# A change to a kernel

A Trainium2 kernel in raw Bass. Each change is traced through the code before it is run; then its result is given, and at the end why.

## The kernel

This version passes the check below. Parts that the changes do not touch are left out, as marked.

~~~python
import numpy as np
from contextlib import ExitStack
import concourse.bass as bass
from concourse import mybir
F32 = mybir.dt.float32
F32R = mybir.dt.float32r
BF16 = mybir.dt.bfloat16
I32 = mybir.dt.int32
U32 = mybir.dt.uint32
ALU = mybir.AluOpType
ACT = mybir.ActivationFunctionType
AX = mybir.AxisListType
P = 128
D = 512
H = 4
C = D // H
KC = D // P
F = 32
FS = 3 * F + 2
NE = 8
SLOPE = 0.2
# ... lines 22 to 28 left out
TAIL = 9
WARM = 6
LEAD = 7
R = 18
OWN, SRC = 0, 1
XR = 8
# ... lines 35 to 41 stand in the diff
GX = 9
OR = 6
FY = 8
RT = 5
VR = 12
def pipeline(n, steps):
    for k in range(-max(a for _, a in steps), n):
        for step, ahead in steps:
            if 0 <= k + ahead < n:
                step(k + ahead)
def need(eng, sem, value):
    if value > 0:
        eng.wait_ge(sem, value)
def chunks(ap):
    return ap.rearrange("p (c n) -> p c n", c=KC)
def heads(ap):
    return ap.rearrange("p (h c) -> p h c", h=H)
def bcast(row):
    return row.rearrange("(a d) -> a d", a=1).to_broadcast([P, row.shape[0]])
def as_row(row):
    return row.rearrange("(a d) -> a d", a=1)
# ... lines 63 to 70 left out
def group(nc, c, name, products, **rings):
    s = {p: c.enter_context(nc.semaphore(f"{name}_{p}")) for p in products.split()}
    for p, n in rings.items():
        s[p] = [c.enter_context(nc.semaphore(f"{name}_{p}{u}")) for u in range(n)]
    c.callback(lambda: clear(nc, [q for v in s.values() for q in (v if type(v) is list else [v])]))
    return s
def build(nc, x, xT, xT_rest, src, dst, w, out):
    N, E = x.shape[0], src.shape[0]
    n_tiles = -(-N // P)
    n_full, n_rest = divmod(N, P)
    e_full, e_rest = divmod(E, P)
    e_tiles = e_full + (e_rest > 0)
    T = e_tiles
    W = T + len(group_sizes(T))
# ... lines 85 to 91 stand in the diff
    nT_table = nc.dram_tensor("nT_table", [-(-n_tiles // GT), P, KC, GT * P], F32, kind="Internal")
    with ctx:
        g = dict(N=N, E=E, n_tiles=n_tiles, n_full=n_full, n_rest=n_rest, e_full=e_full, e_rest=e_rest, e_tiles=e_tiles, T=T,
                 w=w, x=x, xT=xT, xT_rest=xT_rest, src=src, dst=dst, rows=rows, touched=touched, ordered=ordered, trails=trails,
                 out=out, nT_table=nT_table)
        g["ident"] = sb("ident", [P, P])
# ... lines 98 to 100 left out
        g["whi"], g["wlo"] = sb("whi", [P, KC, D], F32R), sb("wlo", [P, KC, D], F32R)
        g["node_slot"] = sb("node_slot", [P, n_tiles], I32)
        g["gathered"] = [ctx.enter_context(nc.semaphore(f"gathered{u}")) for u in range(R)]
        g["gathered_before"] = [0] * R
# ... lines 105 to 107 left out
        g["banks"] = [ctx.enter_context(nc.psum_tensor(f"bank{i}", [P, D], F32)) for i in range(8)]
        gnn = ExitStack()
        def sb(name, shape, dt=F32):
            return gnn.enter_context(nc.sbuf_tensor(name, shape, dt))
        g["wr"] = sb("wr", [P, KC, D])
        g["att"] = [sb(f"v_att{l}", [P, D]) for l in range(2)]
        g["shift"] = [sb(f"v_shift{l}", [P, D]) for l in range(2)]
# ... lines 115 to 133 left out
        with ExitStack() as c:
            def sb(name, shape, dt=F32):
                return c.enter_context(nc.sbuf_tensor(name, shape, dt))
# ... lines 137 to 146 left out
def transform_first(nc, g):
    N, E, T, w = g["N"], g["E"], g["T"], g["w"]
    n_tiles, n_full, n_rest = g["n_tiles"], g["n_full"], g["n_rest"]
# ... lines 150 to 153 left out
    A = n_tiles
    psL, psH = banks[0:3], [banks[3][:, 0:A], banks[3][:, 256:256 + A]]
# ... lines 156 to 163 left out
    def size(t):
        return P if t < n_full else n_rest
# ... lines 166 to 169 left out
    with ExitStack() as c:
        def sb(name, shape, dt=F32):
            return c.enter_context(nc.sbuf_tensor(name, shape, dt))
# ... lines 173 to 176 left out
        row = sb("t0_row", [P, DR, 2, D])
# ... lines 178 to 187 left out
        before = sb("before", [P, P])
# ... lines 189 to 201 left out
        s = group(nc, c, "t0", "wl_loaded w_mean w_centred w_high w_low wr_loaded vectors_loaded att_loaded edges_loaded "
# ... lines 203 to 205 left out
                  loaded=XR, loaded_T=TR, stored=DR)
        block = c.enter_context(nc.Block(no_gpsimd_drain=True))
        @block.sync
        def _(sp):
            sp.dma_start(wl[:, :, :], weight_view(w["Wl0"])).then_inc(s["wl_loaded"], 16)
            def load(t):
                r, u = size(t), t % XR
                need(sp, s["normed"], t - XR + 1)
                sp.dma_start(xin[0:r, u, :], x[t * P:t * P + r, :]).then_inc(s["loaded"][u], 16)
# ... lines 215 to 221 left out
            def store(t):
                r, u = size(t), t % DR
                sp.wait_ge(s["normed"], t + 1)
                sp.wait_ge(s["left"], t + 1)
                sp.dma_start(table[t * P:t * P + r, :, :], row[0:r, u, :, :]).then_inc(s["stored"][u], 16)
            pipeline(n_tiles, [(load, 9), (load_T, 8), (store, 0)])
            for u in range(DR):
                sp.wait_ge(s["stored"][u], 16 * len(range(u, n_tiles, DR)))
        @block.gpsimd
        def _(pool):
            pool.memset(ident[:, :], 1.0).then_inc(s["zeroed"], 1)
            pool.memset(earlier[:, :], 1.0).then_inc(s["zeroed"], 1)
            pool.memset(before[:, :], 1.0).then_inc(s["zeroed"], 1)
            pool.memset(src_i[:, :], 0).then_inc(s["zeroed"], 1)
            pool.memset(dst_i[:, :], N).then_inc(s["zeroed"], 1)
# ... lines 237 to 239 left out
            pool.memset(pad[:, 0:P * T - E, 0:1], N).then_inc(s["zeroed"], 1)
# ... lines 241 to 270 left out
        def _(act):
# ... lines 272 to 279 left out
            act.dma_start(g["shift"][0][:, :], bcast(w["bl0"])).then_inc(s["vectors_loaded"], 16)
            act.dma_start(add_bias[:, :], bcast(w["bias0"])).then_inc(s["vectors_loaded"], 16)
            act.wait_ge(s["w_centred"], 1)
            act.copy(whi[:, :, :], wl[:, :, :]).then_inc(s["w_high"], 1)
            act.dma_start(g["wr"][:, :, :], weight_view(w["Wr0"])).then_inc(s["wr_loaded"], 16)
            for l in range(2):
                act.dma_start(g["att"][l][:, :], bcast(w[f"att{l}"])).then_inc(s["att_loaded"], 16)
            def root(t):
                r, m = size(t), mv[0:size(t), t % MR, :]
                act.wait_ge(s["aggregated"], t + 1)
                act.activation(m[:, 1:2], m[:, 1:2], ACT.Sqrt, bias=eps[0:r, :]).then_inc(s["scale"], 1)
# ... lines 291 to 296 left out
            def high(t):
# ... lines 298 to 300 left out
                act.copy(hi[:, b, :, 0:r], xTin[:, t % TR, :, 0:r]).then_inc(s["high"], 1)
# ... lines 302 to 309 left out
            act.wait_ge(s["wr_loaded"], 16)
            act.wait_ge(s["att_loaded"], 32)
        @block.vector
        def _(dve):
            linked = 0
            def link(ins):
                nonlocal linked
                linked += 1
                ins.then_inc(s["chain"], 1)
                dve.wait_ge(s["chain"], linked)
# ... lines 320 to 335 left out
            dve.wait_ge(s["vectors_loaded"], 32)
            link(dve.tensor_tensor(g["shift"][0][:, :], g["shift"][0][:, :], add_bias[:, :], ALU.add))
# ... lines 338 to 342 left out
            def measure(t):
                r, u, b = size(t), t % XR, t % 2
                dve.wait_ge(s["loaded"][u], 16 * (t // XR + 1))
# ... lines 346 to 349 left out
            def invert(t):
                m = mv[0:size(t), t % MR, :]
                dve.wait_ge(s["scale"], t + 1)
# ... lines 353 to 355 left out
            def low(t):
                r, b = size(t), t % 2
                dve.wait_ge(s["high"], t + 1)
                need(dve, s["multiplied"], t - 1)
                dve.tensor_tensor(lo[:, b, :, 0:r], xTin[:, t % TR, :, 0:r], hi[:, t % 3, :, 0:r].bitcast(F32),
                                  ALU.subtract).then_inc(s["low"], 1)
            def left(t):
                r, u, m = size(t), t % DR, mv[0:size(t), t % MR, :]
                dve.wait_ge(s["multiplied"], t + 1)
                need(dve, s["stored"][u], 16 * (t // DR))
                dve.scalar_tensor_tensor(row[0:r, u, 1, :], psL[t % 3][0:r, :], m[:, 1:2], g["shift"][0][0:r, :],
                                         ALU.mult, ALU.add).then_inc(s["left"], 1)
            def one_hots(t):
                if t < hist_tiles:
# ... lines 370 to 372 left out
                    dve.tensor_tensor(of_hi[:, a:b, :], count[:, 0:A].unsqueeze(1).to_broadcast([P, b - a, A]),
                                      hi_f[:, a:b].unsqueeze(2).to_broadcast([P, b - a, A]), ALU.is_equal).then_inc(s["one_hots"], 1)
# ... lines 375 to 408 left out
            def derive(t):
# ... lines 410 to 420 left out
                dve.tensor_copy(tail[:, :], dest[:, T:T + 1].to_broadcast([P, P])).then_inc(s["tail_spread"], 1)
# ... lines 422 to 426 left out
                a, at = 0, 0
                for n in group_sizes(T):
# ... lines 429 to 431 left out
                    a, at = a + H * (n + 1), at + n
# ... lines 433 to 447 left out
        def _(pe):
# ... lines 449 to 454 left out
            def multiply(t):
                r, ps = size(t), psL[t % 3]
                pe.wait_ge(s["low"], t + 1)
                need(pe, s["left"], t - 2)
                multiply_split(pe, ps[0:r, :], hi[:, t % 3, :, 0:r], lo[:, t % 2, :, 0:r], whi, wlo).then_inc(s["multiplied"], 1)
# ... lines 460 to 469 left out
            def offset_sums(t):
                if t == OFFSETS:
                    pe.wait_ge(s["hist_copied"], 1)
                    for n in range(2):
                        pe.matmul(psO[:, 0:A], before[:, :], hist[:, n, :], start=(n == 0), stop=(n == 1))
# ... lines 475 to 494 left out
                if t == DERIVE:
                    pe.wait_ge(s["tail_spread"], 1)
                    pe.transpose(psO[:, 0:P], tail[:, :], ident[:, :]).then_inc(s["tail_row"], 1)
            pipeline(n_tiles, [(digits_across, 6), (look_up, 4), (multiply, 2), (histogram, 0), (offset_sums, 0), (tails_across, 0)])
def edge_signals(nc, c, layer):
# ... lines 500 to 508 stand in the diff
    same_w, gap_w = g["same_w"], g["gap_w"]
    ident, banks, whi, wlo = g["ident"], g["banks"], g["whi"], g["wlo"]
    psT, psR, psW, psA, psN = banks[0:2], banks[2:4], banks[4], banks[5], banks[5:8]
    halves = table[:, :, :].rearrange("n a d -> (n a) d")
    whole = table[:, :, :].rearrange("n a d -> n (a d)")
    places = touched[:, :].rearrange("(p t) d -> p t d", p=P)
    following = "Wl1" if layer == 0 else "gfc1T"
# ... lines 516 to 520 left out
    def span(i):
        a = H * (first[i] + i)
        return a, a + H * (sizes[i] + 1)
    def columns(buf, i):
        a, b = span(i)
        return heads(buf[:, a:b])
    def columns2(buf, i):
        a, b = span(i)
        return buf[:, :, a:b].rearrange("p a (h n) -> p a h n", h=H)
# ... lines 530 to 552 left out
        if t - WR < near:
            need(eng, s["summed"], t - WR + 1)
        else:
            eng.wait_ge(s["near_added"], t - WR - near + 1)
    def due(k, at):
        return [t for t in range(T) if at[t] == k]
# ... lines 559 to 565 stand in the diff
        acc = sb("acc", [P, AR, D])
        root_bias = sb("root_bias", [33, D], F32R)
        lg = sb("lg", [P, 2, H * W])
        top, total = sb("top", [P, H * W]), sb("total", [P, H * W])
        peak, inv = (sb(k, [P, H * (top_size + 1)]) for k in ("peak", "inv"))
        picked2 = sb("picked2", [P, 2, H])
        trail = sb("trail", [P, 2, H])
        best, gain, sums, scale4 = (sb(k, [P, H]) for k in ("best", "gain", "sums", "scale4"))
        raw = w1[:, 0:KC, :]
        brow = w2[0:33, 0:2, :]
        first_row, joined = w1[:, 0, :], w1[:, 1, :]
        others = z[:, 0, :, :].rearrange("p a d -> p (a d)").rearrange("p (q b h) -> p q b h", q=P, b=2)
        share, weigh_s = heads(z[:, 1, 0, :]), heads(z[:, 1, 1, :])
        share_T = heads(z[:, 2, 0, :])
        picked = nT[:, :, :, :].rearrange("p b c n -> p (b c n)")[:, 0:2 * H * T].rearrange("p (a h t) -> p a h t", a=2, h=H)
        got, got0 = g["gathered"], list(g["gathered_before"])
        w_added, w0 = g["w_added"], [layer * 16 * len(range(2 * u, T - TAIL, WR)) for u in range(WR // 2)]
        for t in range(T):
            g["gathered_before"][t % R] += 32
        late = [t for t in range(T) if sum_at[t] >= T]
        @block.sync
        def _(sp):
            for q in (0, 32):
                sp.dma_start(brow[q:q + 1, 0, :], as_row(w[f"br{layer}"])).then_inc(s["b_loaded"], 16)
                sp.dma_start(brow[q:q + 1, 1, :], as_row(w[f"bias{layer}"])).then_inc(s["b_loaded"], 16)
            sp.dma_start(raw, weight_view(w[following])).then_inc(s["w_loaded"], 16)
            def store(t):
                u = t % AR
                sp.wait_ge(s["summed"], t + 1)
                sp.dma_start(places[:, t, :], acc[:, u, :]).then_inc(s["stored"][u], 16)
# ... lines 596 to 605 left out
        def _(pool):
            def gather(t):
                u = t % R
                need(pool, s["weighted"], t - R + 1)
                pool.indirect_dma_start(ring[:, u, 0:2, :].rearrange("p a d -> p (a d)"), None, whole,
                                        bass.IndirectOffsetOnAxis(g["dst_row"][:, t:t + 1].bitcast(U32), 0)).then_inc(got[u], 16)
                pool.indirect_dma_start(ring[:, u, 2, :], None, halves,
                                        bass.IndirectOffsetOnAxis(g["src_row"][:, t:t + 1].bitcast(U32), 0)).then_inc(got[u], 16)
            def add_own(t):
                if t % 2 == 0 or t >= near:
                    return
                b = (t - 1) % WR
# ... lines 618 to 623 stand in the diff
            for k in range(-LEAD, steps):
                if 0 <= k + 1 < T:
                    product_own(k + 1)
                for t in due(k, added_at):
                    add_own(t)
                if 0 <= k + LEAD < T:
                    gather(k + LEAD)
            pool.wait_ge(s["cleared"], 1)
            for u in range(AR):
                pool.wait_ge(s["stored"][u], 16 * len(range(u, T, AR)))
# ... lines 634 to 639 left out
            pool.wait_ge(g["join_stored"], 16 * (layer + 1))
        @block.scalar
        def _(act):
# ... lines 643 to 648 left out
            def exps(t):
# ... lines 650 to 654 left out
                act.activation(lg[:, :, a:b], lg[:, :, a:b], ACT.Exp).then_inc(s["exps"], 1)
            def weigh(t):
                i, u, b = group_of[t], t % R, t % WR
                act.wait_ge(s["shares"], i + 1)
# ... lines 659 to 673 left out
            act.activation(share, share, ACT.Exp).then_inc(s["share_exps"], 1)
            act.activation(gain[:, :], gain[:, :], ACT.Exp).then_inc(s["share_exps"], 1)
            act.wait_ge(s["share_T"], 1)
            act.copy(share_T, heads(psW[:, :])).then_inc(s["share_copied"], 1)
        @block.vector
        def _(dve):
            linked = 0
            def link(ins):
                nonlocal linked
                linked += 1
                ins.then_inc(s["chain"], 1)
                dve.wait_ge(s["chain"], linked)
# ... lines 686 to 693 left out
            dve.tensor_tensor(root_bias[32:33, :], brow[32:33, 0, :], root_bias[32:33, :].bitcast(F32),
                              ALU.subtract).then_inc(s["ready"], 1)
            dve.wait_ge(s["w_high"], 1)
            dve.tensor_tensor(wlo[:, :, :], raw, whi[:, :, :].bitcast(F32), ALU.subtract).then_inc(s["w_low"], 1)
            def pair_sums(t):
                u, b = t % R, t % ZR
# ... lines 700 to 719 stand in the diff
                if not is_last(t):
                    return
                i = group_of[t]
                at, n = first[i], sizes[i]
# ... lines 724 to 729 stand in the diff
                                       ALU.add))
                link(dve.tensor_tensor(m, lg[:, OWN, a:b], lg[:, SRC, a:b], ALU.max))
                link(dve.tensor_tensor_scan(m, gap_w[:, a:b], m, -BIG, ALU.add, ALU.max))
                link(dve.tensor_tensor_scan(back(top, a, b), back(gap_w, a + 1, b + 1), m[:, ::-1], -BIG, ALU.add, ALU.max))
                dve.tensor_tensor(lg[:, :, a:b], lg[:, :, a:b], top[:, a:b].unsqueeze(1).to_broadcast([P, 2, b - a]),
                                  ALU.subtract).then_inc(s["bottom"], 1)
            def sums_up(t):
# ... lines 737 to 741 left out
                carry = columns2(lg, i)[:, SRC, :, 0]
                dve.wait_ge(s["exps"], i + 1)
                if i:
                    link(dve.tensor_tensor(carry, carry, columns(total, i - 1)[:, :, sizes[i - 1]], ALU.mult))
                link(dve.tensor_tensor(q, lg[:, OWN, a:b], lg[:, SRC, a:b], ALU.add))
                link(dve.tensor_tensor_scan(total[:, a:b], same_w[:, a:b], q, 0.0, ALU.mult, ALU.add))
                link(dve.tensor_tensor_scan(v[:, ::-1], back(gap_w, a + 1, b + 1), back(total, a, b), -BIG, ALU.add, ALU.max))
                link(dve.reciprocal(v, v))
                dve.tensor_tensor(lg[:, :, a:b], lg[:, :, a:b], v.unsqueeze(1).to_broadcast([P, 2, b - a]),
                                  ALU.mult).then_inc(s["shares"], 1)
            def weigh_too(t):
                i, u, b = group_of[t], t % R, t % WR
# ... lines 754 to 761 stand in the diff
                    dve.wait_ge(w_added[b // 2], w0[b // 2] + 16 * (t // WR + 1))
                    added = w1[:, b, :]
                else:
                    dve.wait_ge(s["near_added"], t - near + 1)
                    added = psN[t % 3][:, :]
                need(dve, s["stored"][t % AR], 16 * (t // AR))
                if t == 0:
                    dve.tensor_copy(acc[:, 0, :], added).then_inc(s["summed"], 1)
                elif group_of[t] == group_of[t - 1]:
                    dve.wait_ge(s["summed"], t)
                    dve.scalar_tensor_tensor(acc[:, t % AR, :], acc[:, (t - 1) % AR, :], same[:, t:t + 1], added,
                                             ALU.mult, ALU.add).then_inc(s["summed"], 1)
                else:
                    carried = columns2(lg, group_of[t])[:, SRC, :, 0]
                    dve.wait_ge(s["summed"], t)
                    for h in range(H):
                        last = dve.scalar_tensor_tensor(acc[:, t % AR, h * C:(h + 1) * C], acc[:, (t - 1) % AR, h * C:(h + 1) * C],
# ... lines 779 to 790 left out
            for k in range(-3, T):
# ... lines 792 to 797 left out
                if k == T - 1:
                    dve.wait_ge(s["shares"], NC)
# ... lines 800 to 822 left out
            dve.tensor_tensor(share, share, best[:, :].unsqueeze(2).to_broadcast([P, H, P]), ALU.subtract).then_inc(s["share_in"], 1)
# ... lines 824 to 832 left out
            dve.wait_ge(g["row_fetched"], 16 * (layer + 1))
# ... lines 834 to 843 left out
        def _(pe):
            def transposes(t):
                u = t % R
                pe.wait_ge(got[u], got0[u] + 32 * (t // R + 1))
# ... lines 848 to 851 left out
            def roots(t):
# ... lines 853 to 859 left out
                pe.matmul(psR[b][:, :], bias_ones[:, :], root_bias[:, :], start=False, stop=True).then_inc(s["root"], 1)
            def add_near(t):
                b = t % WR
                pe.wait_ge(s["weighted"], t + 1 - helped_to(t))
                need(pe, s["weighted_too"], helped_to(t))
                if t >= near + 3:
                    pe.wait_ge(s["summed"], t - 2)
                pe.matmul(psN[t % 3][:, :], ident[:, :], w1[:, b, :], start=True, stop=False)
                pe.matmul(psN[t % 3][:, :], ident[:, :], w2[:, b, :], start=False, stop=True).then_inc(s["near_added"], 1)
            pipeline(T, [(transposes, 5), (roots, 4)])
# ... lines 870 to 872 left out
            for h in range(H):
# ... lines 874 to 877 left out
            for h in range(H):
                last = pe.matmul(psA[:, h * C:(h + 1) * C], share_T[:, h, :], acc[:, (T - 1) % AR, h * C:(h + 1) * C],
# ... lines 880 to 883 left out
    while sum(sizes) < T - sum(LAST):
        sizes.append(min(G, T - sum(LAST) - sum(sizes)))
    return sizes + list(LAST)
def fetch_over(pool, g, layer, to, t, r, sem):
    pool.indirect_dma_start(to, None, g["touched"][layer][:, :],
# ... lines 889 to 895 stand in the diff
    n_tiles, n_full, n_rest = g["n_tiles"], g["n_full"], g["n_rest"]
    before, table = g["rows"][0], g["rows"][1]
    ident, whi, wlo, banks = g["ident"], g["whi"], g["wlo"], g["banks"]
    psT, psL = banks[0:3], banks[3:6]
    def size(t):
        return P if t < n_full else n_rest
    with ExitStack() as c:
        def sb(name, shape, dt=F32):
            return c.enter_context(nc.sbuf_tensor(name, shape, dt))
        add_bias = sb("add_bias1", [P, D])
# ... lines 906 to 912 stand in the diff
        @block.sync
        def _(sp):
            def load(t):
                r, u = size(t), t % VR
                need(sp, s["features"], t - VR + 1)
# ... lines 918 to 924 stand in the diff
                sp.wait_ge(s["stored"][u], 16 * len(range(u, n_tiles, VR)))
        @block.gpsimd
        def _(pool):
            def fetch(t):
# ... lines 929 to 950 stand in the diff
            shift = g["shift"][1]
# ... lines 952 to 967 stand in the diff
                dve.wait_ge(s["high"], t + 1)
                need(dve, s["multiplied"], t - 1)
                dve.tensor_tensor(lo[:, b, :, 0:r], chunks(psT[t % 3][:, :])[:, :, 0:r], hi[:, t % 3, :, 0:r].bitcast(F32),
                                  ALU.subtract).then_inc(s["low"], 1)
# ... lines 972 to 979 stand in the diff
                r, b = size(t), t % 3
                pe.wait_ge(s["features"], t + 1)
                need(pe, s["low"], t - 2)
                for cc in range(KC):
                    last = pe.transpose(psT[b][:, cc * P:cc * P + r], row[0:r, t % VR, 0, cc * P:(cc + 1) * P], ident[0:r, 0:r])
                last.then_inc(s["transposed"], 1)
            def multiply(t):
                r, ps = size(t), psL[t % 3]
                pe.wait_ge(s["low"], t + 1)
                need(pe, s["left"], t - 2)
                multiply_split(pe, ps[0:r, :], hi[:, t % 3, :, 0:r], lo[:, t % 2, :, 0:r], whi, wlo).then_inc(s["multiplied"], 1)
            pipeline(n_tiles, [(transposes, 5), (multiply, 2)])
# ... lines 992 to 997 left out
def gate_signals(nc, c):
    return group(nc, c, "g", "b_loaded x1 stats aggregated scale inverted offset normed transposed high low multiplied units "
              "summed weights_set norms_loaded norm_merged norms shifted", loaded=GX, stored=OR, stored_T=2)
def gate(nc, g, inputs, s, block):
    N, w, x = g["N"], g["w"], g["x"]
    n_tiles, n_full, n_rest = g["n_tiles"], g["n_full"], g["n_rest"]
    before, out, nT_table = g["rows"][1], g["out"], g["nT_table"]
# ... lines 1005 to 1007 left out
    def size(t):
        return P if t < n_full else n_rest
    def width(q):
        return min(N - q * GT * P, GT * P)
    with ExitStack() as c:
        def sb(name, shape, dt=F32):
            return c.enter_context(nc.sbuf_tensor(name, shape, dt))
        unit_bias = sb("g_unit_bias", [P, KC])
        freed = g["turned"][:, :, :, :].rearrange("p u c n -> p (u c n)")
        xin, vin = (freed[:, k * GX * D:(k + 1) * GX * D].rearrange("p (u d) -> p u d", u=GX) for k in range(2))
        x1 = sb("g_x1", [P, XR, D])
        nrm = sb("g_nrm", [P, 2, D])
        shifted = sb("g_shifted", [P, OR, D])
# ... lines 1021 to 1026 left out
        unit_sums = sb("g_unit_sums", [P, KC, groups])
        replaced, replaced0 = g["gathered"], list(g["gathered_before"])
        for t in range(n_tiles):
            g["gathered_before"][t % GX] += 16
        @block.sync
        def _(sp):
# ... lines 1033 to 1039 stand in the diff
                sp.wait_ge(s["shifted"], t + 1)
                sp.dma_start(out[t * P:t * P + r, :], shifted[0:r, u, :]).then_inc(s["stored"][u], 16)
            def store_T(t):
                q, last = divmod(t, GT)
                if last == GT - 1 or t == n_tiles - 1:
                    n = width(q)
                    sp.wait_ge(s["high"], t + 1)
                    sp.dma_start(nT_table[q, :, :, 0:n], nT[:, q % 2, :, 0:n]).then_inc(s["stored_T"][q % 2], 16)
            pipeline(n_tiles, [(load, 14), (store, 1), (store_T, 3)])
            inputs["load"](sp)
        @block.gpsimd
        def _(pool):
            def fetch(t):
                r, u = size(t), t % GX
                pool.wait_ge(s["loaded"][u], 32 * (t // GX + 1))
                fetch_over(pool, g, 1, vin[0:r, u, :], t, r, replaced[u])
            pipeline(n_tiles, [(fetch, 0)])
        @block.scalar
        def _(act):
            act.dma_start(unit_bias[:, :], w["gfc1_b"]).then_inc(s["b_loaded"], 16)
            for rows in inputs["norm_rows"]:
                act.dma_start(rows[0][0:1, :], as_row(w[rows[1]])).then_inc(s["norms_loaded"], 16)
                act.dma_start(rows[0][1:NE + 1, :], w["tv_" + rows[1]]).then_inc(s["norms_loaded"], 16)
# ... lines 1063 to 1065 left out
            def root(t):
                r, m = size(t), mv[0:size(t), t % MR, :]
                act.wait_ge(s["aggregated"], t + 1)
                act.activation(m[:, 1:2], m[:, 1:2], ACT.Sqrt, bias=eps[0:r, :]).then_inc(s["scale"], 1)
# ... lines 1070 to 1076 left out
            def high(t):
# ... lines 1078 to 1080 left out
                at = (t % GT) * P
                act.copy(hi[:, q % 3, :, at:at + r], chunks(psT[b][:, :])[:, :, 0:r])
                need(act, s["stored_T"][q % 2], 16 * (q // 2))
                act.copy(nT[:, q % 2, :, at:at + r], chunks(psT[b][:, :])[:, :, 0:r]).then_inc(s["high"], 1)
            def relu(t):
                q, cc = divmod(t, GT)
                m, n = q * KC + cc, width(q)
                act.wait_ge(s["multiplied"], m + 1)
# ... lines 1089 to 1097 left out
        def _(dve):
            def residual(t):
                r, u = size(t), t % GX
                dve.wait_ge(replaced[u], replaced0[u] + 16 * (t // GX + 1))
                need(dve, s["normed"], t - XR + 1)
                dve.tensor_tensor(x1[0:r, t % XR, :], xin[0:r, u, :], vin[0:r, u, :], ALU.add).then_inc(s["x1"], 1)
# ... lines 1104 to 1110 left out
            def invert(t):
                r, m = size(t), mv[0:size(t), t % MR, :]
                dve.wait_ge(s["scale"], t + 1)
# ... lines 1114 to 1116 left out
            def shift(t):
                r, u = size(t), t % OR
                need(dve, s["stored"][u], 16 * (t // OR))
                dve.tensor_tensor(shifted[0:r, u, :], x1[0:r, t % XR, :], g["ln_b"][0:r, :], ALU.add).then_inc(s["shifted"], 1)
            def low(t):
                r, b, q = size(t), t % 3, t // GT
                dve.wait_ge(s["high"], t + 1)
                at = (t % GT) * P
                dve.tensor_tensor(lo[:, q % 3, :, at:at + r], chunks(psT[b][:, :])[:, :, 0:r],
                                  hi[:, q % 3, :, at:at + r].bitcast(F32), ALU.subtract).then_inc(s["low"], 1)
# ... lines 1127 to 1135 left out
            dve.tensor_reduce(g["unit_sum"][:, :], unit_sums[:, :, :], AX.X, ALU.add).then_inc(s["summed"], 1)
        @block.tensor
        def _(pe):
# ... lines 1139 to 1148 left out
            def multiply(t):
                q, cc = divmod(t, GT)
                m, n, b, cols = q * KC + cc, width(q), q % 3, slice(cc * P, (cc + 1) * P)
                pe.wait_ge(s["low"], min(q * GT + GT, n_tiles))
# ... lines 1153 to 1157 left out
                last.then_inc(s["multiplied"], 1)
            pe.wait_ge(s["weights_set"], 2)
            pe.wait_ge(s["norms_loaded"], 64)
            for n, rows in enumerate(inputs["norm_rows"]):
                need(pe, s["norms"], n)
                pe.matmul(psN[:, :], norm_weights[:, :], rows[0][:, :], start=True, stop=True).then_inc(s["norm_merged"], 1)
# ... lines 1164 to 1167 left out
def merge_inputs(nc, c, signals, w, g):
    w1m, b1m = g["w1m"], g["b1m"]
    def sb(name, shape):
        return c.enter_context(nc.sbuf_tensor(name, shape, F32))
# ... lines 1172 to 1178 left out
    high = c.enter_context(nc.sbuf_tensor("w2_high", [FS, D], F32R))
# ... lines 1180 to 1182 left out
    loaded = signals["loaded"]
    loads = KC + 3 + 4 * 3 + 2 * 2
    def load(sp):
        for cc in range(KC):
            sp.dma_start(tv1[:, cc, :, :], w["tv_W1T"][cc * P:(cc + 1) * P, :, :]).then_inc(loaded, 16)
        sp.dma_start(w1m[:, :, 0, :], w["W1T"].rearrange("(c p) f -> p c f", p=P)).then_inc(loaded, 16)
        for q in range(0, 3 * F, F):
            sp.dma_start(tv2[q:q + F, :, :], w["tv_W2T"]).then_inc(loaded, 16)
            sp.dma_start(w2m[q:q + F, :], w["W2T"]).then_inc(loaded, 16)
            sp.dma_start(tvb1[q:q + F, :], w["tv_b1T"]).then_inc(loaded, 16)
            sp.dma_start(b1m[q:q + F, :], w["b1"].rearrange("(f a) -> f a", a=1)).then_inc(loaded, 16)
        for q in (3 * F, 3 * F + 1):
            sp.dma_start(tv2[q:q + 1, :, :], w["tv_b2"].rearrange("(a e) d -> a e d", a=1)).then_inc(loaded, 16)
            sp.dma_start(w2m[q:q + 1, :], w["b2"].rearrange("(a d) -> a d", a=1)).then_inc(loaded, 16)
        sp.dma_start(gfc2T[:, :, :], w["gfc2T"].rearrange("(c p) e -> p c e", p=P)).then_inc(loaded, 16)
        sp.dma_start(gfc2b[:, :], bcast(w["gfc2_b"])).then_inc(loaded, 16)
    return dict(tv1=tv1, w2m=w2m, tv2=tv2, tvb1=tvb1, gfc2T=gfc2T, gfc2b=gfc2b, norm_rows=norm_rows, load=load,
                high=high, is_low=is_low, gv=gv, spread=spread, b1_gain=b1_gain, b1_terms=b1_terms,
                loaded=loaded, all_loaded=16 * loads)
def merge_signals(nc, c):
    return group(nc, c, "m", "loaded spread product gated chain flags first_ready second_ready")
def merge(nc, g, inputs, s, gating, block):
    banks, unit_sum, n_nodes = g["banks"], g["unit_sum"], g["N"]
    tv1, w2m, tv2, tvb1, gfc2T, gfc2b, loaded, all_loaded = (inputs[k] for k in (
        "tv1", "w2m", "tv2", "tvb1", "gfc2T", "gfc2b", "loaded", "all_loaded"))
    high, is_low, spread, gv, b1_gain, b1_terms = (inputs[k] for k in ("high", "is_low", "spread", "gv", "b1_gain", "b1_terms"))
# ... lines 1209 to 1219 left out
    def _(pe):
        pe.wait_ge(loaded, all_loaded)
# ... lines 1222 to 1225 left out
        last.then_inc(s["product"], 1)
    @block.vector
    def _(dve):
        n = 0
        def link(ins):
            nonlocal n
            n += 1
            ins.then_inc(s["chain"], 1)
            dve.wait_ge(s["chain"], n)
# ... lines 1235 to 1237 left out
        dve.wait_ge(loaded, all_loaded)
        dve.wait_ge(s["product"], 1)
# ... lines 1240 to 1255 left out
def ffn(nc, out, g, s, merging, gating, block):
    N, nT_table = g["N"], g["nT_table"]
    n_tiles, n_full, n_rest = g["n_tiles"], g["n_full"], g["n_rest"]
# ... lines 1259 to 1263 left out
    def size(t):
        return P if t < n_full else n_rest
# ... lines 1266 to 1270 left out
    with ExitStack() as c:
        def sb(name, shape):
            return c.enter_context(nc.sbuf_tensor("f_" + name, shape, F32))
# ... lines 1274 to 1294 left out
        def _(pool):
# ... lines 1296 to 1299 left out
            for u in range(OR):
                pool.wait_ge(gating["stored"][u], 16 * len(range(u, n_tiles, OR)))
# ... lines 1302 to 1305 left out
        def _(dve):
            def low_units(t):
                def step(q):
                    n, b, low = width(q), q % 2, slice(F, 2 * F)
                    dve.wait_ge(s["units"], q + 1)
                    dve.tensor_scalar(full[low, b, 0:n], psH[b][low, 0:n], b1m[low, 0:1], 0.0, ALU.add, ALU.max).then_inc(s["full"], 1)
# ... lines 1312 to 1322 left out
            def invert(t):
                m = mv[0:size(t), t % MR, :]
                dve.wait_ge(s["scale"], t + 1)
# ... lines 1326 to 1328 left out
            def scale(t):
# ... lines 1330 to 1334 left out
        def _(act):
            def units(t):
                def step(q):
# ... lines 1338 to 1340 left out
                    act.activation(hidden[0:3 * F, b, 0:n], psH[b][0:3 * F, 0:n], ACT.Relu, bias=b1m[:, 0:1]).then_inc(s["units"], 1)
                group_at(t, step)
            def root(t):
                r, m = size(t), mv[0:size(t), t % MR, :]
                act.wait_ge(s["aggregated"], t + 1)
                act.activation(m[:, 1:2], m[:, 1:2], ACT.Sqrt, bias=eps[0:r, :]).then_inc(s["scale"], 1)
            def centre(t):
# ... lines 1348 to 1351 left out
                act.activation(y[0:r, u, :], psO[t % FO][0:r, :], ACT.Identity, scale=m[:, 1:2], bias=m[:, 0:1]).then_inc(s["centred"], 1)
            act.wait_ge(merging["first_ready"], 2)
            for u in range(OR):
                act.wait_ge(gating["stored"][u], 16 * len(range(u, n_tiles, OR)))
            pipeline(n_tiles, [(centre, 3), (root, 5), (units, 11)])
        @block.tensor
        def _(pe):
# ... lines 1359 to 1368 left out
            def second(t):
                r, q, at, ps = size(t), t // GT, (t % GT) * P, psO[t % FO]
# ... lines 1371 to 1415 left out
~~~

## The check

Each version is built for the chip and then run in the instruction-level simulator with its race detector on. The run must end, and the outputs must be finite and agree with the reference within bounds. A version can fail by a data race, a semaphore race, a deadlock, NaN or inf, wrong values, a read of memory that it has not written, or a refusal by the build. The simulator fills memory that was never written with NaN and refuses most reads of bytes that still belong to an earlier tile.

## Change 1, to the kernel above

~~~diff
--- before.py
+++ after.py
@@ -35,7 +35,8 @@
 TR = 4
 DR = 5
 MR = 8
-AR = 6
+AR = (6, 5)
+SPLIT = (False, True)
 WR = 6
 ZR = 3
 GT = 4
@@ -85,7 +86,7 @@
     ctx = ExitStack()
     def sb(name, shape, dt=F32):
         return ctx.enter_context(nc.sbuf_tensor(name, shape, dt))
-    rows = [nc.dram_tensor(f"rows{l}", [N, 2, D], F32, kind="Internal") for l in range(2)]
+    rows = [nc.dram_tensor(f"rows{l}", [N, 2, D + H * l], F32, kind="Internal") for l in range(2)]
     touched = [nc.dram_tensor(f"touched{l}", [P * T, D], F32, kind="Internal") for l in range(2)]
     ordered = nc.dram_tensor("ordered", [P * T + T, 2], I32, kind="Internal")
     trails = [nc.dram_tensor(f"trails{l}", [P, 2 * H], F32, kind="Internal") for l in range(2)]
@@ -500,9 +501,12 @@
     return group(nc, c, f"e{layer}", "w_loaded w_high w_low b_loaded chain ready transposed featT root z leaky product product_own logit "
               "bottom exps shares weighted weighted_too near_added summed trail_set trail_stored others_loaded "
               "share_exps share_sums share_in share_T share_copied shared joined cleared",
-              stored=AR)
+              stored=AR[layer])
+def globals_of(layer):
+    return AR[layer], SPLIT[layer]
 def edge_pass(nc, layer, g, s, block):
-    T, w = g["T"], g["w"]
+    T, w, AR, split = g["T"], g["w"], globals_of(layer)[0], globals_of(layer)[1]
+    DX = D + H * split
     table, touched, trails = g["rows"][layer], g["touched"][layer], g["trails"][layer]
     att, wr, bias_ones = g["att"][layer], g["wr"], g["bias_ones"]
     same, gap, start_gap, first_end = (g[k] for k in ("same", "gap", "start_gap", "first_end"))
@@ -559,7 +563,7 @@
     with ExitStack() as c:
         def sb(name, shape, dt=F32):
             return c.enter_context(nc.sbuf_tensor(f"{name}_e{layer}", shape, dt))
-        ring = sb("ring", [P, R, 3, D])
+        ring = sb("ring", [P, R, 3, DX])
         nT = sb("nT", [P, 2, KC, P])
         z = sb("z", [P, ZR, 2, D])
         w1, w2 = sb("w1", [P, WR, D]), sb("w2", [P, WR, D])
@@ -618,6 +622,8 @@
                 pool.wait_ge(s["weighted"], t + 1)
                 pool.dma_start(w1[:, b:b + 2, :], w2[:, b:b + 2, :], accum_op=ALU.add).then_inc(w_added[b // 2], 16)
             def product_own(t):
+                if split:
+                    return
                 b = t % ZR
                 pool.wait_ge(s["leaky"], t + 1)
                 pool.tensor_tensor(z[:, b, 0, :], z[:, b, 0, :], att[:, :], ALU.mult).then_inc(s["product_own"], 1)
@@ -700,20 +706,29 @@
                 dve.wait_ge(got[u], got0[u] + 32 * (t // R + 1))
                 dve.wait_ge(s["root"], t + 1)
                 need(dve, s["logit"], t - ZR + 1)
-                dve.tensor_tensor(z[:, b, :, :], psR[t % 2][:, :].unsqueeze(1).to_broadcast([P, 2, D]), ring[:, u, 1:3, :],
+                dve.tensor_tensor(z[:, b, :, :], psR[t % 2][:, :].unsqueeze(1).to_broadcast([P, 2, D]), ring[:, u, 1:3, 0:D],
                                   ALU.add).then_inc(s["z"], 1)
             def leaky(t):
                 b = t % ZR
                 dve.wait_ge(s["z"], t + 1)
+                if split:
+                    dve.scalar_tensor_tensor(z[:, b, :, :], z[:, b, :, :], 0.0, att[:, :].unsqueeze(1).to_broadcast([P, 2, D]),
+                                             ALU.max, ALU.mult).then_inc(s["leaky"], 1)
+                    return
                 dve.scalar_tensor_tensor(z[:, b, :, :], z[:, b, :, :], SLOPE, z[:, b, :, :], ALU.mult, ALU.max).then_inc(s["leaky"], 1)
             def product(t):
+                if split:
+                    return
                 b = t % ZR
                 dve.wait_ge(s["leaky"], t + 1)
                 dve.tensor_tensor(z[:, b, 1, :], z[:, b, 1, :], att[:, :], ALU.mult).then_inc(s["product"], 1)
             def logits(t):
                 b, i = t % ZR, group_of[t]
-                dve.wait_ge(s["product"], t + 1)
-                dve.wait_ge(s["product_own"], t + 1)
+                if split:
+                    dve.wait_ge(s["leaky"], t + 1)
+                else:
+                    dve.wait_ge(s["product"], t + 1)
+                    dve.wait_ge(s["product_own"], t + 1)
                 dve.tensor_reduce(columns2(lg, i)[:, :, :, t - first[i] + 1], z[:, b, :, :].rearrange("p a (h c) -> p a h c", h=H), AX.X,
                                   ALU.add).then_inc(s["logit"], 1)
             def peaks(t):
@@ -724,6 +739,10 @@
                 a, b = span(i)
                 l, m = columns2(lg, i), peak[:, 0:b - a]
                 dve.wait_ge(s["logit"], t + 1)
+                if split:
+                    u = at % R
+                    link(dve.tensor_tensor(l[:, :, :, 1:], l[:, :, :, 1:],
+                                           ring[:, u:u + n, 1:3, D:DX].rearrange("p n a h -> p a h n"), ALU.add))
                 if i:
                     dve.tensor_scalar(l[:, SRC, :, 0], columns(top, i - 1)[:, :, sizes[i - 1]], gap[:, at:at + 1], None, ALU.add)
                 link(dve.tensor_tensor(l[:, OWN, :, 1:], l[:, OWN, :, 1:], start_gap[:, at:at + n].unsqueeze(1).to_broadcast([P, H, n]),
@@ -754,8 +773,8 @@
                 shares = columns2(lg, i)[:, :, :, t - first[i] + 1].unsqueeze(3).to_broadcast([P, 2, H, C])
                 dve.wait_ge(s["shares"], i + 1)
                 need_weights_free(dve, t)
-                dve.tensor_tensor(heads(w1[:, b, :]), heads(ring[:, u, 2, :]), shares[:, SRC, :, :], ALU.mult)
-                dve.tensor_tensor(heads(w2[:, b, :]), heads(ring[:, u, 1, :]), shares[:, OWN, :, :], ALU.mult).then_inc(s["weighted_too"], 1)
+                dve.tensor_tensor(heads(w1[:, b, :]), heads(ring[:, u, 2, 0:D]), shares[:, SRC, :, :], ALU.mult)
+                dve.tensor_tensor(heads(w2[:, b, :]), heads(ring[:, u, 1, 0:D]), shares[:, OWN, :, :], ALU.mult).then_inc(s["weighted_too"], 1)
             def accumulate(t):
                 b = t % WR
                 if t < near:
@@ -889,7 +908,7 @@
                             bass.IndirectOffsetOnAxis(g["node_slot"][0:r, t:t + 1].bitcast(U32), 0),
                             bounds_check=P * g["T"] - 1, oob_is_err=False).then_inc(sem, 16)
 def second_signals(nc, c):
-    return group(nc, c, "t1", "vectors_loaded shifted wr_loaded negative exps features transposed high low multiplied left",
+    return group(nc, c, "t1", "vectors_loaded shifted wr_loaded negative exps features transposed high low multiplied left attended left_att",
               loaded=VR, stored=VR)
 def transform_second(nc, g, s, block):
     N, w = g["N"], g["w"]
@@ -906,7 +925,9 @@
         vin = sb("vin", [P, VR, D])
         mn = sb("mn", [P, 4, D])
         hi, lo = sb("t1_hi", [P, 3, KC, P], F32R), sb("t1_lo", [P, 2, KC, P], F32R)
-        row = sb("t1_row", [P, VR, 2, D])
+        row = sb("t1_row", [P, VR, 2, D + H])
+        att_low = sb("t1_att_low", [P, D])
+        by_att = sb("t1_by_att", [P, 2, D])
         replaced, replaced0 = g["gathered"], list(g["gathered_before"])
         for t in range(n_tiles):
             g["gathered_before"][t % VR] += 16
@@ -918,7 +939,7 @@
                 sp.dma_start(vin[0:r, u, :], before[t * P:t * P + r, 1, :]).then_inc(s["loaded"][u], 16)
             def store(t):
                 r, u = size(t), t % VR
-                sp.wait_ge(s["left"], t + 1)
+                sp.wait_ge(s["left_att"], t + 1)
                 sp.dma_start(table[t * P:t * P + r, :, :], row[0:r, u, :, :]).then_inc(s["stored"][u], 16)
             pipeline(n_tiles, [(load, 11), (store, 0)])
             for u in range(VR):
@@ -929,22 +950,32 @@
                 r, u = size(t), t % VR
                 pool.wait_ge(s["loaded"][u], 16 * (t // VR + 1))
                 fetch_over(pool, g, 0, vin[0:r, u, :], t, r, replaced[u])
-            pipeline(n_tiles, [(fetch, 0)])
+            def attend(t):
+                r, b = size(t), t % 2
+                pool.wait_ge(s["left"], t + 1)
+                need(pool, s["left_att"], t - 1)
+                pool.tensor_tensor(by_att[0:r, b, :], row[0:r, t % VR, 1, 0:D], att_low[0:r, :], ALU.mult).then_inc(s["attended"], 1)
+            pipeline(n_tiles, [(fetch, 8), (attend, 0)])
         @block.scalar
         def _(act):
             act.dma_start(g["shift"][1][:, :], bcast(w["bl1"])).then_inc(s["vectors_loaded"], 16)
             act.dma_start(add_bias[:, :], bcast(w["bias1"])).then_inc(s["vectors_loaded"], 16)
             act.dma_start(g["wr"][:, :, :], weight_view(w["Wr1"])).then_inc(s["wr_loaded"], 16)
+            def negative(t):
+                r, u, b = size(t), t % VR, t % 4
+                act.wait_ge(replaced[u], replaced0[u] + 16 * (t // VR + 1))
+                need(act, s["features"], t - 3)
+                act.activation(mn[0:r, b, :], vin[0:r, u, :], ACT.Relu, scale=-1.0).then_inc(s["negative"], 1)
             def exps(t):
                 r, b = size(t), t % 4
                 act.wait_ge(s["negative"], t + 1)
-                act.activation(mn[0:r, b, :], mn[0:r, b, :], ACT.Exp).then_inc(s["exps"], 1)
+                act.activation(mn[0:r, b, :], mn[0:r, b, :], ACT.Exp, scale=-1.0).then_inc(s["exps"], 1)
             def high(t):
                 r, b = size(t), t % 3
                 act.wait_ge(s["transposed"], t + 1)
                 need(act, s["multiplied"], t - 2)
                 act.copy(hi[:, b, :, 0:r], chunks(psT[b][:, :])[:, :, 0:r]).then_inc(s["high"], 1)
-            pipeline(n_tiles, [(high, 4), (exps, 7)])
+            pipeline(n_tiles, [(high, 4), (exps, 7), (negative, 8)])
             act.wait_ge(s["wr_loaded"], 16)
         @block.vector
         def _(dve):
@@ -952,16 +983,15 @@
             dve.wait_ge(s["vectors_loaded"], 32)
             dve.tensor_tensor(shift[:, :], shift[:, :], add_bias[:, :], ALU.add).then_inc(s["shifted"], 1)
             dve.wait_ge(s["shifted"], 1)
-            def negative(t):
-                r, u, b = size(t), t % VR, t % 4
-                dve.wait_ge(replaced[u], replaced0[u] + 16 * (t // VR + 1))
-                need(dve, s["features"], t - 3)
-                dve.tensor_scalar(mn[0:r, b, :], vin[0:r, u, :], 0.0, None, ALU.min).then_inc(s["negative"], 1)
+            dve.tensor_scalar(att_low[:, :], g["att"][1][:, :], SLOPE, None, ALU.mult).then_inc(s["shifted"], 1)
+            dve.wait_ge(s["shifted"], 2)
+            dve.tensor_scalar(g["att"][1][:, :], g["att"][1][:, :], 1.0 - SLOPE, None, ALU.mult).then_inc(s["shifted"], 1)
             def features(t):
                 r, u, b = size(t), t % VR, t % 4
                 dve.wait_ge(s["exps"], t + 1)
+                dve.wait_ge(replaced[u], replaced0[u] + 16 * (t // VR + 1))
                 need(dve, s["stored"][u], 16 * (t // VR))
-                dve.scalar_tensor_tensor(row[0:r, u, 0, :], mn[0:r, b, :], -1.0, vin[0:r, u, :], ALU.add,
+                dve.scalar_tensor_tensor(row[0:r, u, 0, 0:D], mn[0:r, b, :], -1.0, vin[0:r, u, :], ALU.add,
                                          ALU.max).then_inc(s["features"], 1)
             def low(t):
                 r, b = size(t), t % 2
@@ -972,8 +1002,13 @@
             def left(t):
                 r, u = size(t), t % VR
                 dve.wait_ge(s["multiplied"], t + 1)
-                dve.tensor_tensor(row[0:r, u, 1, :], psL[t % 3][0:r, :], shift[0:r, :], ALU.add).then_inc(s["left"], 1)
-            pipeline(n_tiles, [(low, 3), (features, 6), (left, 1), (negative, 8)])
+                dve.tensor_tensor(row[0:r, u, 1, 0:D], psL[t % 3][0:r, :], shift[0:r, :], ALU.add).then_inc(s["left"], 1)
+            def left_att(t):
+                r, u = size(t), t % VR
+                dve.wait_ge(s["attended"], t + 1)
+                dve.tensor_reduce(row[0:r, u, 1, D:], by_att[0:r, t % 2, :].rearrange("p (h c) -> p h c", h=H), AX.X,
+                                  ALU.add).then_inc(s["left_att"], 1)
+            pipeline(n_tiles, [(low, 5), (features, 8), (left, 3), (left_att, 1)])
         @block.tensor
         def _(pe):
             def transposes(t):
@@ -1033,7 +1068,7 @@
             def load(t):
                 r, u = size(t), t % GX
                 need(sp, s["x1"], t - GX + 1)
-                sp.dma_start(vin[0:r, u, :], before[t * P:t * P + r, 1, :]).then_inc(s["loaded"][u], 16)
+                sp.dma_start(vin[0:r, u, :], before[t * P:t * P + r, 1, 0:D]).then_inc(s["loaded"][u], 16)
                 sp.dma_start(xin[0:r, u, :], x[t * P:t * P + r, :]).then_inc(s["loaded"][u], 16)
             def store(t):
                 r, u = size(t), t % OR
~~~

### Trace

1. Hunks in order.
- `AR` becomes `(6, 5)`; `SPLIT = (False, True)`.
- `rows[l]` in DRAM becomes `[N, 2, D + H * l]`: 512 wide for layer 0, 516 for layer 1.
- `edge_signals` takes `stored=AR[layer]`; `edge_pass` gets local `AR`, `split`, `DX`.
- `ring` becomes `[P, R, 3, DX]`.
- `product_own` and `product` return early when split.
- `pair_sums` and `weigh_too` slice `ring` with `0:D`; `leaky` gets a max/mult form; `logits` takes `leaky`.
- `peaks` adds `ring[:, u:u + n, 1:3, D:DX]` into `lg`.
- `second_signals` gains `attended`, `left_att`.
- `row` in `transform_second` becomes `[P, VR, 2, 516]`; new `att_low`, `by_att`.
- `store` now depends on `left_att`.
- Pool gains `attend`, pipeline `(fetch, 8), (attend, 0)`.
- `negative` moves from DVE to ACT as Relu with scale -1; `exps` gets scale -1.
- DVE scales `att_low` and `g["att"][1]`; `features`, `left` write `0:D`; new `left_att`; new offsets `(low, 5), (features, 8), (left, 3), (left_att, 1)`.
- `gate` loads `before[..., 1, 0:D]`.

2. Layer 0 shapes. `DX = 512 + 4 * False = 512`, `AR = 6`, `rows[0]` is `[N, 2, 512]`. The load `before[t * P:t * P + r, 1, :]` in `transform_second` reads `rows[0]`, 512 wide into `vin[0:r, u, :]` of 512. Layer 0 is the old program.

3. SBUF space. `ring` grows by 18 × 3 × 4 × 4 = 864 bytes in layer 1; `acc` shrinks by one slot, 2048 bytes. In `transform_second`: `row` grows 12 × 2 × 16 = 384 bytes, `att_low` 2048, `by_att` 4096, in all 6528 bytes. The other allocations alive there are left out, so the total cannot be formed.

4. Arithmetic. Relu(-v) = -min(v, 0), and Exp with scale -1 gives exp(min(v, 0)), as before. Leaky splits as 0.2 z + 0.8 max(z, 0). The second term is the new `leaky` with `att` scaled by `1.0 - SLOPE`. The first term, summed per head, has a part from the gathered row (`left_att`) and a part from `psR`. The `psR` part is dropped; it is broadcast over both OWN and SRC and belongs to the destination node, so it is constant inside one softmax segment and cancels. No value error follows from the printed lines.

5. New pipelines, deadlock question. DVE order per k: low(k+5), features(k+8), left(k+3), left_att(k+1). k=-8: features(0) needs `exps` 1. ACT: negative(0) at k=-8 needs `replaced[0]`, given by fetch(0) on Pool at k=-8; exps(0) at k=-7. k=-5: low(0) needs `high` 1, from `transposed` 1, from `features` 1, issued. PE per k: transposes(k+5), multiply(k+2); transposes(t) needs low(t-3), multiply(t) needs low(t) and left(t-3). On PE, multiply(t) sits behind transposes(t+3), which needs features(t+3) and low(t). On DVE left(t) at k=t-3 follows features(t+5), so features(t+3) is out already. features(t+5) needs exps(t+5), at ACT k=t-2, behind high(t+2), which needs transposes(t+2) and multiply(t-1), both ahead of multiply(t) on PE and fed by earlier DVE steps. low(t+2) at k=t-3 needs high(t+2) and `multiplied` t+1, that is multiply(t), which needs low(t) and left(t-3), issued. No cycle there.

6. Pool against DVE. left_att(t) at DVE k=t-1 needs attend(t), at Pool k=t, behind fetch(t+8). fetch(t+8) needs load(t+8), at SP k=t-3, behind store(t-4), which needs left_att(t-4); load(t+8) needs features(t-4). All earlier. features(t) needs `stored[u]` of tile t-12: t=12 at DVE k=4, store(0) needs left_att(0) at k=-1. The chain runs.

7. `by_att` slots. attend(t) writes slot t % 2 after `need(pool, s["left_att"], t - 1)`, which covers left_att(t-2), the last reader of that slot. left_att reads after `attended` t+1. Closed on both sides.

8. `att_low`. Written on DVE before any `left`, with `dve.wait_ge(s["shifted"], 2)` behind it; Pool reads it only after `left` ≥ 1. Ordered through DVE. The rescale of `g["att"][1]` follows the same `shifted` 2, so the read for `att_low` is finished first. Its reader is in the next phase; the phase boundary lines are left out.

9. `mn` and `vin`. negative(t) writes slot t % 4 after `features` t-3, covering features(t-4); exps(t-4) on ACT lies before that features. exps takes `negative` t+1. `vin` reload needs features(t-12), which follows exps and negative of that tile. `replaced[u]` gets 16 per use, and the next fetch is gated through load, so the counts are unambiguous.

10. Who writes `row` of shape `[P, 12, 2, 516]`? The three writers: `features` writes `row[0:r, u, 0, 0:D]`, `left` writes `row[0:r, u, 1, 0:D]`, `left_att` writes `row[0:r, u, 1, D:]`. Columns 512..515 of half 0, `row[0:r, u, 0, D:]`, have no writer, and no memset follows `sb("t1_row", ...)`; the diff prints the allocations through `replaced, replaced0` without one. The store reads `row[0:r, u, :, :]`, both halves at the full 516 columns. At t=0, u=0, it reads elements 512..515 of each partition's slot, 16 bytes that this tensor never wrote. `t1_row` is allocated in the stack of `transform_second`, after `transform_first` and the layer 0 edge pass released their tensors (`ring`, `z`, `w1`, `w2`, `acc`), so these bytes most likely still belong to an earlier tile. The simulator refuses such a read. This happens at store(0) on every schedule.

11. If the bytes were merely fresh. The store would still be a read of memory that it has not written; were such reads let through, NaN would go to `rows[1][:, 0, 512:516]`, then by the gather of `whole` into `ring[:, u, 0, 512:516]`. `peaks` reads only `1:3`, so the printed lines never compute with it. `transposes` reads half 0 in lines that are left out.

12. Edge pass, layer 1. Gather rows are 1032 and 516 elements, matching `ring[:, u, 0:2, :]` and `ring[:, u, 2, :]`. `ring[:, u:u + n, ...]` needs `at % 18 + n ≤ 18`; `G` and `LAST` are left out, so the bound cannot be checked. The operand has partition plus three dims after the rearrange, like `l`. The read of `ring` in `peaks` precedes `shares`, hence `weighted`, which gates the next gather. The ACT `weigh` reads of `ring` are left out and untouched by the diff; a full-width read there would misfit at 516. The new `leaky` uses a broadcast `att` as second tensor with three dims; the Trainium skill does not say that this is refused. `acc` with 5 slots keeps the `stored[t % AR]` rule and the ring size matches `AR[layer]`.

13. Weighing. The one fault that the printed lines show on every schedule is the store of `row[0:r, u, :, :]` reading the four unwritten columns of half 0, met at tile 0 of `transform_second`, before anything in the layer 1 edge pass runs. A refusal by the build for space, the ring slice or an unseen shape is possible and would come earlier, but rests on lines left out. The forecast is a read of unwritten or stale memory.

Verdict before the run: it reads memory that it has not written, or goes out of bounds (chance of passing: 17 in 100).

### Result

The version read memory that it had not written, or went out of bounds.

~~~text
RuntimeError: Attempt to read data for sbuf tensor t1_row (id: 95) accessed memory that's potentially conflicting with
  - ring_e0 (line 565, 
~~~

## Trying a fix

Step 10 found it: `t1_row` in the message is `row`, whose half 0 has no writer for columns 512 to 515. The store reads them over stale `ring_e0` bytes (its line 565; the rest is cut). One fill of every slot serves all stores and keeps the gathered rows whole.

~~~diff
--- before.py
+++ after.py
@@ -984,4 +984,5 @@
             dve.tensor_tensor(shift[:, :], shift[:, :], add_bias[:, :], ALU.add).then_inc(s["shifted"], 1)
             dve.wait_ge(s["shifted"], 1)
+            dve.memset(row[:, :, 0, D:], 0.0)
             dve.tensor_scalar(att_low[:, :], g["att"][1][:, :], SLOPE, None, ALU.mult).then_inc(s["shifted"], 1)
             dve.wait_ge(s["shifted"], 2)
~~~

The fill precedes the instruction counted by `shifted` 2, which DVE awaits before any `left_att`, so every store follows it. No later writer touches those columns, so slot reuse keeps the zeros. No space or count changes. The simulator was reached, so shapes and space built. The remaining risk is a hidden race or value fault in the layer 1 edge pass, which had not run. Chance of passing: 77 in 100.

The patched version passed the check.

The pass confirms that writing columns 512 to 515 of half 0 before the first store is enough, and that nothing hidden fails the check; the patched version was not run on a chip. The patch writes the bytes that the store reads, adds no wait and gives up no part of the change. It changes no value that a printed line computes with, so it likely only quiets the check and mends nothing that a chip would get wrong. Storing half 0 at `0:D` might not do alone: the gather of `whole` would then read unwritten columns of `rows1`; this was not run.

## Why change 1 failed

The rule comes from the check: most reads of bytes that still belong to an earlier tile are refused, this store's among them, whether or not a later instruction computes with them. Before the change `row` was 512 wide, and `features` and `left` filled both halves of each slot, so the same whole-slot store read only written bytes.

On a chip the stale bytes would travel into `ring[:, u, 0, D:DX]`, which no printed line computes with, so likely only the checker objects; the `transposes` and `roots` lines are left out, and this is not run.

The trace in hindsight. Step 10 decided it, and its guess at the earlier owner listed `ring`.

Steps 3, 8, 11 and 12 rested on left-out lines. The patched version adds the memset alone, so its pass settles them for this check: the space fits, `ring[:, u:u + n, ...]` stays in bounds, the new `leaky` operands build, and the unseen `weigh` and `transposes` reads cause no failure. It also drops the `psR` term of step 4 and still agrees with the reference. The trace named no second fault.

To carry over. When a staging tensor is widened and only some of its slices get the new columns written, list every writer's column range and compare it with the full-width DMA that stores the slot; columns that nobody writes need a write under that tensor's name before the store that reads them, or must be left out of that store and, unless something else writes them in the stored rows, of every later read of the stored rows.
